# A change to a kernel

A Trainium2 kernel in raw Bass. Each change is traced through the code before it is run; then its result is given, and at the end why.

## The inputs

From the reference program:

~~~python
kernel_name = 'mk_decoder_preln_d2_seqx_r8_c795b5'
~~~

The reference program's inputs, by name, type and shape:

~~~text
x: float32 [4, 256, 256]
ctx_512: float32 [4, 512, 64]
L0_attn_q1_w: float32 [256, 256]
L0_attn_k1_w: float32 [256, 256]
L0_attn_q2_w: float32 [256, 256]
L0_attn_k2_w: float32 [256, 256]
L0_attn_v_w: float32 [256, 256]
L0_attn_o_w: float32 [256, 256]
L0_attn_lambda_param: float32 [16]
L0_xattn_Wq: float32 [2048, 256]
L0_xattn_w_kc_q: float32 [16, 128, 192]
L0_xattn_w_kc_kv: float32 [16, 128, 64]
L0_xattn_W_qr: float32 [16, 192, 64]
L0_xattn_W_kr: float32 [16, 64, 64]
L0_xattn_Wo: float32 [256, 2048]
L0_ffn_gate_weight: float32 [64, 256]
L0_ffn_inv_mapping: int32 [8, 8]
L0_ffn_mask_up_W: float32 [8, 256, 8]
L0_ffn_gate_W: float32 [8, 176, 256]
L0_ffn_gate_qa: float32 [8, 8, 8, 256]
L0_ffn_gate_qb: float32 [8, 8, 176, 8]
L0_ffn_gate_scale: float32 [8, 176]
L0_ffn_up_W: float32 [8, 176, 256]
L0_ffn_up_qa: float32 [8, 8, 8, 256]
L0_ffn_up_qb: float32 [8, 8, 176, 8]
L0_ffn_up_scale: float32 [8, 176]
L0_ffn_down_W: float32 [8, 256, 176]
L0_ffn_down_qa: float32 [8, 8, 8, 176]
L0_ffn_down_qb: float32 [8, 8, 256, 8]
L0_ffn_down_scale: float32 [8, 256]
L0_ffn_sh_gate_W: float32 [352, 256]
L0_ffn_sh_up_W: float32 [352, 256]
L0_ffn_sh_down_W: float32 [256, 352]
L1_attn_W_in: float32 [1024, 256]
L1_attn_conv_w: float32 [512, 1, 4]
L1_attn_conv_b: float32 [512]
L1_attn_W_out: float32 [256, 512]
L1_attn_W_mlp1: float32 [1024, 256]
L1_attn_W_mlp2: float32 [256, 1024]
L1_xattn_Wq: float32 [2048, 256]
L1_xattn_w_kc_q: float32 [16, 128, 192]
L1_xattn_w_kc_kv: float32 [16, 128, 64]
L1_xattn_W_qr: float32 [16, 192, 64]
L1_xattn_W_kr: float32 [16, 64, 64]
L1_xattn_Wo: float32 [256, 2048]
L1_ffn_w_gate: float32 [704, 256]
L1_ffn_w_up: float32 [704, 256]
L1_ffn_w_down: float32 [256, 704]
L1_ffn_up_reorder_index: int32 [256]
L1_ffn_down_reorder_index: int32 [704]
~~~

## The kernel

This version passes the check below. Parts that the changes do not touch are left out, as marked.

~~~python
from contextlib import ExitStack
import concourse.bass as bass
from concourse import mybir
P = 128
NB, S, D = 4, 256, 256
T = NB * S
TB = S // P
NT = T // P
KD = D // P
H = 16
HD = D // H
LC = 512
LT = LC // P
# ... lines 14 to 16 left out
DI, TAPS, MLP = 512, 4, 1024
XPAD = S + TAPS - 1
# ... lines 19 to 26 left out
NX, NE, MK, MR, MI, TOPK = 64, 8, 8, 8, 176, 6
ML = MI - P
MS = 352
ABSENT = -7.0
EXPERTS = 3
EGU, EQB, EGS, EQA, EDA, EDW, EDS, EXPERT = 0, 768, 1152, 1536, 1792, 1920, 2432, 2688
CQR, CKR, CKC, CWQ, CKV, CWO, CHUNK = 0, 768, 1024, 2048, 3072, 3328, 4352
# ... lines 34 to 39 stand in the diff
ALU = mybir.AluOpType
ACT = mybir.ActivationFunctionType
AX = mybir.AxisListType
RMAX = bass.bass_isa.ReduceOp.max
def carve(region, start, *dims, rows=P, base=0):
    n = 1
    for d in dims:
        n *= d
    ap = region[base:base + rows, start:start + n]
    names = ["a", "b", "c", "d"][:len(dims)]
    if len(dims) > 1:
        ap = ap.rearrange(f"p ({' '.join(names)}) -> p {' '.join(names)}",
                          **dict(zip(names[1:], dims[1:])))
    return ap
# ... lines 54 to 63 left out
def schedule():
    ev = []
    add = lambda *e: ev.append(e)
    n = NB * H
    def folds(layer, c, part):
        if part == 0:
            add("fold_n", layer, c)
        elif part == 1 and layer == 0:
            add("fold_l", c)
        elif part == 2 and layer == 0:
            add("fold_z", c)
        elif part in (1, 2):
            add("fold_y", c, part - 1)
        elif part == 3:
            add("fold_u", layer, c)
    add("norm", "A", 0)
    add("xt", "A", 0)
# ... lines 81 to 83 left out
    for i in range(n + 5):
        b, at = divmod(i, H)
# ... lines 86 to 98 left out
        if i >= 20 and (i - 20) % H == 0:
            add("a_out", (i - 20) // H)
            add("norm", "B", (i - 20) // H)
        if b + 1 < NB:
            if at == 2:
                add("norm", "A", b + 1)
            elif at == 5:
                add("xt", "A", b + 1)
# ... lines 107 to 112 left out
        if i < n and at in FOLDS_AT:
            folds(0, b, FOLDS_AT.index(at))
# ... lines 115 to 127 left out
    def latent(L):
        nxt = "CF"[L]
        def queries(p):
            b, g = divmod(p, H // 2)
            if L == 0:
                add("x_q", b, g)
            else:
                add("r_g", b, g, 0)
                if p >= 1:
# ... lines 137 to 148 stand in the diff
                add("x_turn", L, i - 3, 0)
                add("x_turn", L, i - 3, 1)
            if i < n:
                add("x_exp", L, i)
            if 1 <= i <= n:
                add("x_norm", L, i - 1)
            if i >= 6 and i % 2 == 0 and i - 6 < n:
                add("x_heads", L, (i - 6) // 2)
            p = i // 2 + ahead
            b, g = divmod(p, H // 2)
            if L == 0 and i % 2 == 1 and p < n // 2:
                add("x_q", b, g)
            if L == 1 and i % 2 == 1 and p <= n // 2:
                if p < n // 2:
                    add("r_g", b, g, 0)
                add("r_q", *divmod(p - 1, H // 2))
            if L == 1 and i % 2 == 0 and ahead < p <= n // 2:
                add("r_g", *divmod(p - 1, H // 2), 1)
            if i >= 21 and (i - 21) % H == 0:
                add("x_out", L, (i - 21) // H, 0)
            if i >= 22 and (i - 22) % H == 0:
                add("x_out", L, (i - 22) // H, 1)
                add("norm", nxt, (i - 22) // H)
            if i < n and i % H == H // 2 and i // H + 1 < NB:
                add("kv_turn", L, i // H + 1)
            if L == 1:
# ... lines 175 to 177 left out
    for b in range(NB):
        add("xt", "C", b)
    for part in ("m_gate", "m_wdt", "m_flat", "m_wt"):
        for b in range(NB):
            add(part, b)
    for b in range(NB + 1):
        if b < NB:
            add("m_sg", b)
# ... lines 186 to 192 stand in the diff
    for what, first in ((0, 0), (1, 2), (2, 4), (3, 11)):
        for c in range(FC):
            prepare[first + c // 3].append(("w_fetch", what, c))
    rest = [("w_dmax",), ("w_dall",)] + [("w_quant", 2, p) for p in range(4)]
    for k, e in enumerate(rest):
        prepare[5 + k].append(e)
    for a in range(2):
        rest = [("w_quant", a, p) for p in range(6)] + [("w_turn", a), ("w_gather", a, 0), ("w_gather", a, 1),
                                                        ("w_row", a)]
        for k, e in enumerate(rest):
# ... lines 203 to 210 stand in the diff
        if 2 <= i <= len(m) + 1:
            add("m_g", *m[i - 2])
        if i >= 4 and i % 2 == 0 and i - 4 < len(m):
            add("m_a2", *m[i - 4])
        if i >= 5:
            f, b = m[i - 5]
# ... lines 217 to 248 stand in the diff
    for i, es in forward.items():
        late.setdefault(i - (n + 7) if i >= n + 7 else i, []).extend(es)
    for i in sorted(late):
        for e in late[i]:
            add(*e)
    return ev
PE_STEPS = {"xt", "a_q", "a_k", "a_v", "a_scores", "a_turn", "a_heads", "a_out",
            "kv_turn", "fold_n", "fold_l", "fold_z", "fold_y", "fold_u",
            "m_gate", "m_wdt", "m_flat", "m_wt", "m_sg", "m_su", "m_sy", "m_wx", "m_xe", "m_a", "m_g", "m_a2",
            "m_y", "d_x", "d_z", "d_out", "d_m1", "d_m2",
            "w_count", "w_turn", "w_gather", "w_row", "f_xt", "f_sel", "f_g", "f_u", "f_t", "f_y",
            "x_q", "x_scores", "x_turn", "x_heads", "x_out", "r_g", "r_q"}
WIDE, TURN, HEADS, QUERIES, ANY = (0, 2), (2, 2), (4, 1), (5, 1), (6, 4)
RINGS = {n: ring for ring, names in (
    (WIDE, ("a_scores", "x_scores", "fold_y", "w_turn", "w_gather", "w_row")),
    (HEADS, ("a_heads", "x_heads")),
    (QUERIES, ("a_q", "a_k", "x_q", "r_g"))) for n in names}
# ... lines 266 to 272 left out
def decoder(nc, d, out):
# ... lines 274 to 278 left out
    for e in steps:
        if e[0] in PE_STEPS:
            if e[:2] in (("xt", "C"), ("xt", "E")) and e[2] == 0:
                attention = e[1] == "E"
# ... lines 283 to 286 left out
            ring = RINGS.get(e[0], TURN) if attention else ANY
# ... lines 288 to 291 left out
    norm_no = {e[1:]: n for n, e in enumerate(e for e in steps if e[0] == "norm")}
    xt_no = {e[1:]: n for n, e in enumerate(e for e in steps if e[0] == "xt")}
    with ExitStack() as ctx:
# ... lines 295 to 300 left out
        XT = sb("XT", [P, KD, T])
        ident = sb("ident", [P, P])
        work = sb("work", [P, 20 * 1024])
# ... lines 304 to 308 left out
        def view(e, *dims, rows=P, base=0):
            tensor, start = area(slot_of[e])
            return carve(psum[tensor], start, *dims, rows=rows, base=base)
# ... lines 312 to 325 left out
        side = sb("side", [P, 5 * 1024])
        a_QM = carve(side, 0, 2, 2, S)
        a_KT = carve(side, 1024, 2, S)
        x_KT = carve(side, 1536, 2, LC)
        staged = sb("staged", [P, 2, CHUNK])
        fold = sb("fold", [P, 10 * 1024])
        Z = carve(fold, 0, KD, H * DC)
        Y = carve(fold, 0, KD, H, DCQ)
        N = carve(fold, KD * H * DCQ, H, 2, DC, rows=QH)
        U = carve(fold, KD * H * DCQ + H * 2 * DC, H // 2, D)
# ... lines 336 to 340 left out
        r_cos = carve(work, 11776, 2, S, rows=QH)
        r_sin = carve(work, 12288, 2, S, rows=QH)
        r_M = carve(work, 12800, 2 * 2, 2, S, rows=QH)
        kv = carve(fold, 2048, NB * LT, DC)
        kv_m = carve(fold, 3072, NB * LT, DC)
        k_cos = carve(fold, 4096, LT, DC)
        k_sin = carve(fold, 4352, LT, DC)
# ... lines 348 to 354 stand in the diff
        m_pick = carve(fold, 4352, NE, P)
        m_gw = carve(fold, 5376, KD, NX)
        m_sel = carve(fold, 5504, NX, rows=NX)
        m_inv = carve(work, 17024, NX, rows=NX).bitcast(I32)
        lane = sb("lane", [P, 1])
        w_W = carve(work, 0, 2, FC, D)
        w_tmp = carve(work, 3072, FC, D)
        w_hit = carve_as(work, 4608, BF16, KD, D)
        w_Q = carve_as(fold, 8192, BF16, FC, D)
        w_QT = carve_as(fold, 8960, BF16, KD, FI)
        w_urow = carve(fold, 7168, D).bitcast(I32)
        w_iota = carve(fold, 7424, D)
        w_rows = [carve(side, FI * a, FI) for a in range(2)]
        w_in = [carve_as(side, 2560 + 704 * a, BF16, KD, FI) for a in range(2)]
        w_down = carve_as(side, 3968, BF16, FC, D)
        w_drow = carve(side, 4736, D)
# ... lines 371 to 378 left out
        ones16 = carve_as(side, 4992, BF16, P)
        ident16 = carve_as(side, 5056, BF16, P)
# ... lines 381 to 393 left out
        f_E = [carve(work, at, FI) for at in (19008, 19712, 14848)]
        f_s = sb("f_s", [P, 2, 3, NT])
        d_win = carve(work, 13312, KD, 2 * DI)
        d_wout = carve(work, 15360, DI // P, D)
        d_w1 = carve(work, 16384, KD, MLP)
        d_w2 = carve(work, 18432, MLP // P, D)
        d_conv = sb("d_conv", [P, DI // P, TAPS])
# ... lines 401 to 410 stand in the diff
        m_sc = carve(work, o, NT, NX + 2); o += 528
        m_rep = carve(work, o, NT, NX + 2); o += 528
        m_wd = carve(work, o, NT, NX); o += 512
        m_wdT = carve(work, o, T, rows=NX); o += 1024
        m_flat = carve(work, o, NT, NX); o += 512
        m_val = carve(work, o, NT, NX); o += 512
        m_ex = carve(work, o, NT, NX); o += 512
        m_w = carve(work, o, NT, NX); o += 512
        m_WT = carve(work, o, T); o += 1024
        m_t8 = carve(work, o, NT, 8); o += 64
        m_scal = carve(work, o, NT, NE); o += 64
        m_mx = carve(work, o, NT, NE); o += 64
        m_sum = carve(work, o, NT, NE); o += 64
        m_rsum = carve(work, o, NT, NE); o += 64
# ... lines 425 to 428 left out
        m_AW = carve(work, o, 2, S); o += 512
        m_SG = carve(work, o, 2, 2, S); o += 1024
        m_H = carve(work, o, 4, 2, S)
# ... lines 432 to 444 left out
        dve_step = sem("dve_step")
# ... lines 446 to 463 left out
        d_conv_ready = sem("d_conv_ready")
        d_silu_ready = sem("d_silu_ready")
        d_gated = sem("d_gated")
        d_added = sem("d_added")
        r_tables = sem("r_tables")
# ... lines 469 to 488 left out
        expert_loaded = [sem(f"expert_loaded{f}") for f in range(NE)]
# ... lines 490 to 503 left out
        def full(eng, e):
            eng.wait_ge(slot_full[slot_of[e]], use_of[e] + 1)
        def free(ins, e):
            ins.then_inc(slot_free[slot_of[e]], 1)
        def taken(eng, e):
            eng.wait_ge(slot_free[slot_of[e]], use_of[e] + 1)
        def kv_keys(b, half, t):
            return x_KT[DC * half:DC * half + DC, b % 2, :].rearrange("p (c t k) -> p c t k", t=2, k=P)[:, :, t, :]
# ... lines 512 to 514 left out
        def kv_slot(e, half):
            return view(e, LT // 2, P)[DC * half:DC * half + DC]
# ... lines 517 to 522 left out
        def _(sp):
# ... lines 524 to 554 left out
            for f in range(NE):
# ... lines 556 to 558 left out
                if f >= EXPERTS:
                    full(sp, ("m_y", f - EXPERTS, NB - 1))
# ... lines 561 to 563 left out
            sp.dma_start(d_wout, d["d_wout"]).then_inc(d_loaded, 16)
            sp.dma_start(d_w1, d["d_w1"]).then_inc(d_loaded, 16)
            sp.dma_start(d_w2, d["d_w2"]).then_inc(d_loaded, 16)
            sp.dma_start(d_conv[:, :, :], d["d_conv"]).then_inc(d_loaded, 16)
            sp.dma_start(d_bias[:, :], d["d_bias"]).then_inc(d_loaded, 16)
            full(sp, ("m_y", NE - 1, NB - 1))
            for c in range(4):
                if c >= 2:
                    full(sp, ("fold_u", 1, c - 2))
                sp.dma_start(staged[:, c % 2, :], d["chunks"][4 + c]).then_inc(chunk_loaded[1][c], 16)
                if c == 1:
                    sp.dma_start(r_cos, d["r_cos"]).then_inc(r_tables, 16)
                    sp.dma_start(r_sin, d["r_sin"]).then_inc(r_tables, 16)
            for b in range(NB):
                sp.wait_ge(x_done, TB * (b + 1))
                sp.dma_start(out[b].rearrange("(t p) d -> p t d", p=P), X[:, TB * b:TB * b + TB, :])\
                    .then_inc(out_stored, 16)
            sp.wait_ge(out_stored, 16 * NB)
        @block.gpsimd
        def _(pool):
            pool.memset(neg_half[:, :], -0.5).then_inc(half_set, 1)
# ... lines 585 to 587 left out
            def norm(e):
# ... lines 589 to 669 left out
                    full(pool, ("a_turn", i - 4))
                pool.tensor_tensor(a_A[:, i % 4], a_P[:, i % 3, :, 0, :],
                                   by_map(a_r, i)[:, :, 0].unsqueeze(2).to_broadcast([P, 2, S]), ALU.mult)\
                    .then_inc(a_scaled, 1)
            tail = {"rope": rope, "a_scale": a_scale, "w_start": w_start, "w_fetch": w_fetch, "w_dall": w_dall, "f_product": f_product_, "f_sum": f_sum, "f_add": f_add}
            for e in steps:
                if e[0] == "norm":
# ... lines 677 to 686 stand in the diff
                    pool.tensor_tensor(r_R[:, r], r_R[:, r], r_M[:, r], ALU.add).then_inc(r_ready, 1)
                if e[0] == "m_gate" and e[1] == 0:
                    for f in range(EXPERTS):
                        scale_expert(f)
                if e[0] == "m_y" and e[2] == NB - 1 and e[1] + EXPERTS < NE:
                    scale_expert(e[1] + EXPERTS)
        @block.scalar
        def _(act):
# ... lines 695 to 697 left out
            def xt(e):
                b = e[2]
                full(act, e)
                free(act.activation(XT[:, :, b * S:(b + 1) * S], view(e, KD, S), ACT.Copy), e)
            def a_q(e):
# ... lines 703 to 705 left out
                for m in range(2):
                    ins = act.activation(a_QM[:, e[1] % 2, m, :], view(e, S), ACT.Copy, scale=qmask[:, m:m + 1])
                free(ins, e)
            def a_v(e):
# ... lines 710 to 712 left out
                for t in range(TB):
                    dst = a_V[:, b % 2, t, :].rearrange("p (h c) -> p h c", c=32)[:, :, 0:HD]
                    src = view(e, TB, H, HD)[:, t]
                    ins = act.activation(dst, src, ACT.Copy)
                free(ins, e)
            def a_exp(e):
# ... lines 719 to 727 left out
                free(ins, scores)
            def a_turn(e):
                p, t = divmod(e[1], 2)
                full(act, e)
                free(act.activation(a_AT[:, 2 * p % 8:2 * p % 8 + 2, :, t * P:(t + 1) * P], view(e, 2, TB, P),
                                    ACT.Copy), e)
            def copy_to(dst, *dims, **kw):
                def f(e):
                    full(act, e)
                    free(act.activation(dst(e), view(e, *dims, **kw), ACT.Copy), e)
                return f
            def kv_turn(e):
                _, lay, b = e
                full(act, e)
                for t in range(2):
                    for half in range(2):
                        ins = act.activation(kv_keys(b, half, t), kv_slot(e, t), ACT.Copy)
                free(ins, e)
            def x_q(e):
                _, b, g = e
                full(act, e)
                free(act.activation(x_Q[:, (H // 2 * b + g) % PAIRS, :], view(e, S), ACT.Copy), e)
            def x_exp(e):
# ... lines 751 to 758 left out
                free(ins, scores)
            def x_turn(e):
                _, lay, i, a = e
                full(act, e)
                free(act.activation(turned(i, a), view(e, LT, P), ACT.Copy), e)
            def m_gate(e):
# ... lines 765 to 771 left out
                free(ins, e)
# ... lines 773 to 777 left out
            def m_su(e):
# ... lines 779 to 783 left out
                free(act.activation(m_SS[:, b % 2], view(g, 3, S), ACT.Silu), g)
            def m_wt(e):
                b = e[1]
                full(act, e)
                for half in range(2):
                    ins = act.activation(m_WT[NX * half:NX * half + NX, b * S:(b + 1) * S], view(e, S, rows=NX),
                                         ACT.Copy)
                free(ins, e)
# ... lines 792 to 806 stand in the diff
            def d_x(e):
                b = e[1]
                full(act, e)
                if b == 0:
# ... lines 811 to 825 stand in the diff
            def d_m1(e):
                _, b, half = e
                full(act, e)
                free(act.activation(d_M[:, b % 2, 4 * half:4 * half + 4, :], view(e, 4, S), ACT.Relu), e)
            def fold_y(e):
                _, c, a = e
                full(act, e)
                for h in range(2):
                    n = 4 * c + 2 * a + h
                    src = view(e, 2, 512)[:, h, 0:KD * DCQ].rearrange("p (k q) -> p k q", k=KD)
                    ins = act.activation(Y[:, :, n, :], src, ACT.Copy)
                free(ins, e)
            def w_turn(e):
                full(act, e)
                src = halfwords(e, KD, FC * P)[:, :, 0:FI]
                free(act.activation(w_QT, src, ACT.Copy), e)
            def w_gather(e):
# ... lines 843 to 845 left out
                free(act.activation(w_in[a][:, k, :].rearrange("p (a b) -> p a b", a=2), src, ACT.Copy), e)
            def f_xt(e):
                full(act, e)
                src = halfwords(e, KD, S)
                free(act.activation(f_XT[:, e[1] % 2], src, ACT.Copy), e)
            def f_silu_(e):
# ... lines 852 to 856 left out
                act.activation(f_SG[:, n % 2, :], f_G[:, n % 2, :], ACT.Silu).then_inc(f_silu, 1)
            def f_rescale(e):
                n = e[1]
                act.wait_ge(f_inverse, n + 1)
                act.activation(f_T[n % 3], f_T[n % 3], ACT.Copy, scale=f_s[:, 1, 2, n:n + 1]).then_inc(f_scaled, 1)
            def x_norm(e):
                _, lay, i = e
                if lay == 1:
                    act.wait_ge(x_inverted, i + 1)
                    for a in range(2):
                        ins = act.activation(x_P[:, i % 3, a, :], x_P[:, i % 3, a, :], ACT.Copy,
                                             scale=x_r[:, i % 4, a:a + 1])
                    ins.then_inc(x_norm_ready, 1)
            def f_t(e):
# ... lines 871 to 873 left out
                act.activation(f_TT[:, n % 2, 0:FC - 1, :], src[:, 0:FC - 1, :], ACT.Copy)
                free(act.activation(f_TT[0:FI - (FC - 1) * P, n % 2, FC - 1, :],
                                    src[0:FI - (FC - 1) * P, FC - 1, :], ACT.Copy), e)
            todo = {"xt": xt, "a_q": a_q, "a_v": a_v, "a_exp": a_exp, "a_turn": a_turn,
                    "kv_turn": kv_turn, "x_q": x_q, "r_q": x_q,
                    "fold_n": copy_to(lambda e: N[:, 4 * e[2]:4 * e[2] + 4], 4, 2, DC, rows=QH),
                    "fold_l": copy_to(lambda e: L, 4, DC),
# ... lines 881 to 887 stand in the diff
                    "f_silu": f_silu_, "f_rescale": f_rescale, "f_t": f_t, "x_norm": x_norm,
                    "m_wdt": copy_to(lambda e: m_wdT[:, e[1] * S:(e[1] + 1) * S], S, rows=NX),
                    "m_wt": m_wt,
                    "x_exp": x_exp, "x_turn": x_turn}
            for e in steps:
                if e[0] in todo:
# ... lines 894 to 900 stand in the diff
                dve.wait_ge(dve_step, chain[0])
            def norm(e):
                _, kind, b = e
                n = norm_no[(kind, b)]
                if kind in "GH":
                    for t in range(TB):
                        src = XN[:, TB * b + t, :]
                        ins = dve.scalar_tensor_tensor(out=d_J, in0=src, scalar=1.0, in1=src, op0=ALU.mult,
# ... lines 909 to 914 left out
                    if b >= 2:
                        full(dve, ("xt", kind, b - 2))
                    elif kind == "H":
                        full(dve, ("xt", "G", b + 2))
# ... lines 919 to 933 left out
            def a_k(e):
                full(dve, e)
                free(dve.tensor_copy(a_KT[:, e[1] % 2, :], view(e, S)), e)
            def a_heads(e):
                full(dve, e)
                free(dve.tensor_copy(a_OT[:, e[1] % 4, :], view(e, S)), e)
            def x_out(e):
# ... lines 941 to 943 left out
                free(dve.tensor_tensor(x, view(e, D), x, ALU.add), e)
# ... lines 945 to 969 left out
            def residual(e):
# ... lines 971 to 974 left out
                free(ins, e)
# ... lines 976 to 992 left out
            def x_heads(e):
                full(dve, e)
                free(dve.tensor_copy(x_C[:, e[2] % HEAD_PAIRS, :], view(e, S)), e)
# ... lines 996 to 1018 left out
            def spread(ap, b):
                return per_group(ap, b).unsqueeze(2).to_broadcast([P, TB * NE, MK])
            def m_flat_(e):
# ... lines 1022 to 1024 left out
                free(dve.tensor_copy(m_flat[:, ts, :], view(e, TB, NX)), e)
# ... lines 1026 to 1036 left out
                    .then_inc(m_w_ready, 1)
            def m_su(e):
                b = e[1]
                full(dve, e)
                taken(dve, ("m_sg", b))
                if b >= 2:
                    full(dve, ("m_sy", b - 2))
# ... lines 1044 to 1085 stand in the diff
                full(dve, e)
                for t in range(TB):
                    n = TB * b + t
                    ins = dve.scalar_tensor_tensor(out=X[:, n, :], in0=view(e, TB, D)[:, t],
                                                   scalar=m_scal[:, n, f:f + 1], in1=X[:, n, :],
                                                   op0=ALU.mult, op1=ALU.add)
                free(ins, e)
                taken(dve, e)
            def d_x(e):
# ... lines 1095 to 1114 stand in the diff
                n = XN[:, TB * b:TB * b + TB, :]
                free(dve.tensor_tensor(n, view(e, TB, D), n, ALU.add), e)
                taken(dve, e)
            def d_m2(e):
                b = e[1]
                xb = X[:, TB * b:TB * b + TB, :]
                link(dve.tensor_tensor(xb, xb, XN[:, TB * b:TB * b + TB, :], ALU.add))
                residual(e)
            def r_g(e):
# ... lines 1124 to 1128 left out
                if j >= 2 and a == 0:
                    full(dve, ("r_q", *divmod(j - 2, H // 2)))
# ... lines 1131 to 1134 left out
                for half in range(2):
                    ins = dve.tensor_tensor(r_M[:, n, half, :], q[:, 1 - half, :], r_sin[:, half, :], ALU.mult)
                free(ins, e)
            def over_range(s, b0, n, widest):
                link(dve.tensor_scalar(s[:, 1, b0:b0 + n], widest, 1.0 / FP8_MAX, TINY, ALU.mult, ALU.max))
                return dve.reciprocal(s[:, 2, b0:b0 + n], s[:, 1, b0:b0 + n])
# ... lines 1141 to 1147 left out
            def w_count(e):
# ... lines 1149 to 1160 left out
                free(dve.tensor_scalar(w_mask, view(e, D), 0.0, None, ALU.is_gt), e)
# ... lines 1162 to 1167 left out
            def w_scaled(a, part):
# ... lines 1169 to 1175 left out
                elif part == 0:
# ... lines 1177 to 1181 left out
                elif part == 1:
# ... lines 1183 to 1191 left out
            def w_quant(e):
                _, a, part = e
                w = w_W[:, 1 if a == 0 else 0]
                first = 1 if a == 2 else 3
                if part < first:
                    w_scaled(a, part)
                elif part == first:
                    exponents(w, w_tmp)
                elif part == first + 1:
# ... lines 1201 to 1204 left out
            def f_quant(e):
                _, b, part = e
                v = f_X[:, b % 2]
                if part == 0:
# ... lines 1209 to 1214 left out
                elif part == 1:
# ... lines 1216 to 1224 left out
            def dequantise(e, a, dst):
# ... lines 1226 to 1228 left out
                free(dve.scalar_tensor_tensor(out=dst[:, at], in0=view(e, FH), scalar=f_s[:, 0, 1, n:n + 1],
# ... lines 1230 to 1258 left out
                dve.tensor_tensor(f_TQ[:, n % 2, :], f_T[n % 3], f_E[n % 3], ALU.subtract).then_inc(f_rounded, 1)
            def f_y(e):
                n = e[1]
                full(dve, e)
                if n >= 2:
                    dve.wait_ge(x_done, n - 1)
                free(dve.scalar_tensor_tensor(out=f_Y[:, n % 2, :], in0=view(e, D), scalar=f_s[:, 1, 1, n:n + 1],
# ... lines 1266 to 1272 stand in the diff
                    "a_out": residual,
                    "x_scores": x_scores, "x_norm": x_norm, "x_heads": x_heads, "x_out": x_out}
            for e in steps:
                if e[0] in todo:
                    todo[e[0]](e)
        @block.tensor
        def _(pe):
            def group(o, pairs):
                for n, (l, r) in enumerate(pairs):
                    ins = pe.matmul(o, l, r, start=(n == 0), stop=(n == len(pairs) - 1))
                return ins
            def xt(e):
# ... lines 1285 to 1299 left out
            def a_in(w):
                def f(e):
                    b, g = divmod(e[1], 4)
                    if e[1] == 0:
                        pe.wait_ge(*((aq_weights, 16) if e[0] == "a_q" else (a_weights, 48)))
                        taken(pe, ("xt", "A", 0))
                    elif g == 0:
                        taken(pe, ("xt", "A", b))
# ... lines 1308 to 1315 left out
            def a_scores(e):
                i = e[1]
                p, t = divmod(i, 2)
# ... lines 1319 to 1357 left out
            def kv_turn(e):
                b = e[2]
                pe.wait_ge(kv_roped, b + 1)
                for c in range(LT // 2):
                    pair = kvr[:, LT * b + 2 * c:LT * b + 2 * c + 2, :].rearrange("p t d -> p (t d)")
                    ins = pe.transpose(view(e, LT // 2, P)[:, c], pair, ident[:, :])
# ... lines 1364 to 1382 left out
            def fold_z(e):
# ... lines 1384 to 1387 left out
                for h in range(4):
                    for k in range(KD):
                        ins = pe.matmul(o[:, k, h, :], wq[:, h, k * P:(k + 1) * P], L[:, h, :],
# ... lines 1391 to 1400 left out
            def x_q(e):
# ... lines 1402 to 1404 left out
                taken(pe, ("xt", "B", b))
                return group(view(e, S), [(Z[:, k, g * P:(g + 1) * P], batch(b)[:, k]) for k in range(KD)])
            def x_scores(e):
                _, lay, i = e
                p, t = divmod(i, 2)
                b, g = divmod(p, H // 2)
# ... lines 1411 to 1445 left out
            def m_gate(e):
                b = e[1]
                taken(pe, ("xt", "C", b))
# ... lines 1449 to 1489 left out
            def part(f, at, *dims, **kw):
                return carve(expert[:, f % EXPERTS, :], at, *dims, **kw)
            def m_wx(e):
# ... lines 1493 to 1496 left out
                for half in range(2):
                    rows = slice(NX * half, NX * half + NX)
                    ins = pe.matmul(view(e, 2, 512)[:, half], m_pick[rows, f, :],
                                    m_WT[rows, 512 * half:512 * half + 512], start=True, stop=True)
# ... lines 1501 to 1504 left out
                    rows = slice(NX * k, NX * k + NX)
                    ins = pe.matmul(view(e, 2, 512)[:, k, 0:S], m_mu[rows, f, :], m_WT[rows, b * S:(b + 1) * S],
                                    start=True, stop=True)
                return ins
            def m_a(e):
                _, f, b = e
# ... lines 1511 to 1522 stand in the diff
                        pe.matmul(o[c], gu[:, k, c, :], m_XE[:, i % 3, k, :], start=(k == 0), stop=False)
                taken(pe, ("m_a", f, b))
                for c in range(2):
                    rows = slice(64 * c, 64 * c + 64)
                    pe.matmul(o[c], qb[rows, c, :], m_AW[rows, i % 2, :], start=False, stop=True)
# ... lines 1528 to 1546 stand in the diff
                                 for c in range(2)])
                return ins
            def wide_in(w, at):
                def f(e):
                    b = e[1]
                    c0 = at(e)
                    for c in range(4):
# ... lines 1554 to 1557 left out
            def d_x(e):
                taken(pe, ("xt", "G", e[1]))
                pe.wait_ge(d_loaded, 96)
                return wide_in(d_win, lambda e: 0)(e)
            def d_out(e):
                b = e[1]
                pe.wait_ge(d_gated, b + 1)
                for t in range(TB):
                    ins = group(view(e, TB, D)[:, t], [(d_C[:, b % 2, c, t * P:(t + 1) * P], d_wout[:, c, :])
                                                       for c in range(DI // P)])
                return ins
            def d_m1(e):
                taken(pe, ("xt", "H", e[1]))
                return wide_in(d_w1, lambda e: 4 * e[2])(e)
            def d_m2(e):
                b = e[1]
                taken(pe, ("d_m1", b, 1))
# ... lines 1575 to 1578 left out
            def fold_y(e):
# ... lines 1580 to 1588 left out
            def r_g(e):
                _, b, g, a = e
                if b == 0:
                    taken(pe, ("fold_y", g // 2, g % 2))
                taken(pe, ("xt", "E", b))
                o = view(e, 2, S, rows=QH)
                for half in range(2):
                    ins = group(o[:, half, :], [(Y[:, k, 2 * g + a, half * QH:(half + 1) * QH], batch(b)[:, k])
                                                for k in range(KD)])
                return ins
            def r_q(e):
# ... lines 1600 to 1602 left out
                for a in range(2):
                    ins = group(view(e, S, rows=DC, base=DC * a),
                                [(N[:, 2 * g + a, half, :], r_R[:, 2 * (j % 2) + a, half, :]) for half in range(2)])
# ... lines 1606 to 1648 left out
            def hidden(e):
                name, n, x = e
                a = 0 if name == "f_g" else 1
                b, t = divmod(n, TB)
# ... lines 1653 to 1672 left out
            todo = {"w_count": w_count, "w_turn": w_turn, "w_gather": w_gather, "w_row": w_row, "f_xt": f_xt,
                    "f_sel": f_sel, "f_g": hidden, "f_u": hidden, "f_t": f_t, "f_y": f_y,
                    "d_x": d_x, "d_z": wide_in(d_win, lambda e: 4), "d_out": d_out, "d_m1": d_m1, "d_m2": d_m2,
                    "fold_y": fold_y, "r_g": r_g, "r_q": r_q,
                    "m_gate": m_gate, "m_wdt": m_wdt, "m_flat": m_flat, "m_wt": m_wt, "m_sg": shared_in(m_sgw),
                    "m_su": shared_in(m_suw), "m_sy": m_sy, "m_wx": m_wx, "m_xe": m_xe, "m_a": m_a, "m_g": m_g, "m_a2": m_a2,
                    "m_y": m_y,
                    "xt": xt, "a_q": a_in(a_wq), "a_k": a_in(a_wk), "a_v": a_v, "a_scores": a_scores, "a_turn": a_turn,
# ... lines 1681 to 1683 left out
            for e in steps:
                if e[0] in PE_STEPS:
                    s = slot_of[e]
                    for before in switch.get(e, ()):
# ... lines 1688 to 1691 left out
def host_layout(i):
# ... lines 1693 to 1703 left out
    for n, w1, w2 in (("a_wq", "L0_attn_q1_w", "L0_attn_q2_w"), ("a_wk", "L0_attn_k1_w", "L0_attn_k2_w")):
        w = np.stack([f(w1).T.reshape(D, H, HD), f(w2).T.reshape(D, H, HD)], axis=2)
        a[n] = rows(w.reshape(D, 2 * D), KD).reshape(P, KD, 4, P)
    a["a_wv"] = rows(f("L0_attn_v_w").T, KD)
    wo = np.zeros((4, 4, 32, D), np.float32)
    wo[:, :, :HD, :] = f("L0_attn_o_w").T.reshape(4, 4, HD, D)
# ... lines 1710 to 1722 left out
    a["r_cos"], a["r_sin"] = (w.T.reshape(2, QH, S).transpose(1, 0, 2) for w in (cos, sin))
    chunks = np.zeros((8, P, CHUNK), np.float32)
    for lay in range(2):
        w = {n: f(f"L{lay}_xattn_{n}") for n in ("Wq", "w_kc_q", "w_kc_kv", "W_qr", "W_kr", "Wo")}
# ... lines 1727 to 1729 left out
        wo = w["Wo"].T.reshape(H, KH, D).transpose(1, 0, 2)
# ... lines 1731 to 1734 left out
        for c in range(4):
            h = slice(4 * c, 4 * c + 4)
            for at, v in ((CQR, qr), (CKR, kr), (CKC, kc), (CWQ, wq), (CKV, kvw), (CWO, wo)):
                part = v[:, h].reshape(v.shape[0], -1)
                chunks[4 * lay + c, :part.shape[0], at:at + part.shape[1]] = part
    a["chunks"] = chunks
    a["d_win"] = rows(f("L1_attn_W_in").T, KD)
    a["d_wout"] = rows(f("L1_attn_W_out").T, DI // P)
    a["d_w1"] = rows(f("L1_attn_W_mlp1").T, KD)
    a["d_w2"] = rows(f("L1_attn_W_mlp2").T, MLP // P)
    a["d_conv"] = rows(f("L1_attn_conv_w").reshape(DI, TAPS), DI // P)
    a["d_bias"] = f("L1_attn_conv_b").reshape(DI // P, P).T
    a["lanes"] = np.arange(D, dtype=np.float32).reshape(KD, P).T
    a["iota"] = np.broadcast_to(np.arange(D, dtype=np.float32), (P, D))
    a["f_uidx"] = np.asarray(i["L1_ffn_up_reorder_index"], np.int32)
    a["f_ucol"] = a["f_uidx"].reshape(KD, P).T
    dcol = np.zeros(FC * P, np.int32)
    dcol[:FI] = np.asarray(i["L1_ffn_down_reorder_index"], np.int32)
    a["f_dcol"] = dcol.reshape(FC, P).T
    a["f_didx"] = np.asarray(i["L1_ffn_down_reorder_index"], np.int32).reshape(FI, 1)
    a["f_gate"], a["f_up"] = f("L1_ffn_w_gate"), f("L1_ffn_w_up")
    a["f_down"] = f("L1_ffn_w_down").T
# ... lines 1757 to 1761 left out
    a["m_gw"] = rows(q["gate_weight"].T, KD)
    mu = np.zeros((KD, NX, NE, P), np.float32)
    pick = np.zeros((2, NX, NE, P), np.float32)
    for e in range(NE):
        mu[:, MK * e:MK * (e + 1), e, :] = q["mask_up_W"][e].T.reshape(MK, KD, P).transpose(1, 0, 2)
        for k in range(MK):
            for half in (0, 64):
                pick[:, MK * e + k, e, half + MR * k:half + MR * (k + 1)] = 1.0
    mu, pick = mu.reshape(P, NE, P), pick.reshape(P, NE, P)
    a["m_mu"], a["m_pick"] = mu, pick
    ex = np.zeros((NE, P, EXPERT), np.float32)
    for e in range(NE):
        gu = np.zeros((D, 3, P), np.float32)
        gu[:, 0, :] = q["gate_W"][e].T[:, :P]
        gu[:, 1, :] = q["up_W"][e].T[:, :P]
        gu[:, 2, :ML] = q["gate_W"][e].T[:, P:]
        gu[:, 2, 64:64 + ML] = q["up_W"][e].T[:, P:]
# ... lines 1779 to 1789 left out
        qa = np.concatenate([q["gate_qa"][e].reshape(64, D).T, q["up_qa"][e].reshape(64, D).T], axis=1)
        ex[e, :, EQA:EDA] = rows(qa, KD).reshape(P, -1)
        da = q["down_qa"][e].reshape(64, MI).T
        ex[e, :, EDA:EDA + 64] = da[:P]
        ex[e, :ML, EDA + 64:EDW] = da[P:]
        dw = q["down_W"][e].T
# ... lines 1796 to 1801 left out
    for n, w in (("m_sgw", "sh_gate_W"), ("m_suw", "sh_up_W")):
        wide = np.zeros((D, 3 * P), np.float32)
        wide[:, :MS] = q[w].T
        a[n] = rows(wide, KD)
    wide = np.zeros((3 * P, D), np.float32)
    wide[:MS] = q["sh_down_W"].T
# ... lines 1808 to 1822 left out
~~~

## The check

Each version is built for the chip and then run in the instruction-level simulator with its race detector on. The run must end, and the outputs must be finite and agree with the reference within bounds. A version can fail by a data race, a semaphore race, a deadlock, NaN or inf, wrong values, a read of memory that it has not written, or a refusal by the build. The simulator fills memory that was never written with NaN and refuses most reads of bytes that still belong to an earlier tile.

## Change 1, to the kernel above

~~~diff
--- before.py
+++ after.py
@@ -34,6 +34,8 @@
 HEAD_PAIRS = H // 2 + 2
 FOLDS_AT = (7, 9, 11, 15)
 AHEAD, PAIRS = (2, 3), 4
+ORDER = [(f, b) for f in range(6) for b in range(4)] + [(f, b) for b in range(4) for f in (6, 7)]
+PLACE = {e: i for i, e in enumerate(ORDER)}
 F32 = mybir.dt.float32
 BF16 = mybir.dt.bfloat16
 I32 = mybir.dt.int32
@@ -137,12 +139,13 @@
                     add("r_q", *divmod(p - 1, H // 2))
                 add("r_g", b, g, 1)
         ahead = AHEAD[L]
-        for b in range(NB):
-            add("xt", "BE"[L], b)
+        add("xt", "BE"[L], 0)
         add("kv_turn", L, 0)
         for p in range(ahead):
             queries(p)
         for i in range(n + 7):
+            if i % H == 4 and i // H + 1 < NB:
+                add("xt", "BE"[L], i // H + 1)
             if i < n:
                 add("x_scores", L, i)
             if 3 <= i < n + 3:
@@ -186,7 +189,12 @@
             add("m_su", b)
         if b >= 1:
             add("m_sy", b - 1)
-    m = [(f, b) for f in range(NE) for b in range(NB)]
+    m = ORDER
+    inner = {31: [("norm", "G", 0)], 32: [("xt", "G", 0), ("d_x", 0)],
+             33: [("d_z", 0), ("norm", "G", 1), ("d_conv", 0, 0)],
+             34: [("xt", "G", 1), ("d_x", 1), ("d_conv", 0, 1)],
+             35: [("d_z", 1), ("d_silu", 0), ("norm", "G", 2), ("d_conv", 1, 0)],
+             36: [("xt", "G", 2), ("d_x", 2), ("d_out", 0), ("norm", "H", 0), ("d_conv", 1, 1), ("d_silu", 1)]}
     prepare = {i: [] for i in range(len(m) + 5)}
     prepare[0].append(("w_start",))
     prepare[1].append(("w_count",))
@@ -203,8 +211,8 @@
             prepare[11 + 10 * a + k].append(e)
     for i in range(len(m) + 5):
         if i < len(m):
-            if i % NB == 0:
-                add("m_wx", i // NB)
+            if m[i][1] == 0:
+                add("m_wx", m[i][0])
             add("m_xe", *m[i])
         if 1 <= i <= len(m):
             add("m_a", *m[i - 1])
@@ -217,32 +225,23 @@
             add("m_y", f, b)
             if f == NE - 1:
                 add("norm", "D", b)
-        for e in prepare[i]:
+        for e in prepare[i] + inner.get(i, []):
             add(*e)
-    for b in range(NB):
-        add("norm", "G", b)
-    for t in range(NB + 3):
-        if t < NB:
-            add("xt", "G", t)
-            add("d_x", t)
-            add("d_z", t)
-        if 1 <= t < NB + 1:
-            folds(1, t - 1, 0)
-        if 1 <= t <= NB:
-            add("d_out", t - 1)
-            add("norm", "H", t - 1)
-        if 1 <= t < NB + 1:
-            folds(1, t - 1, 1)
-        if 1 <= t < NB + 1:
-            folds(1, t - 1, 2)
-        if 2 <= t < NB + 2:
-            add("xt", "H", t - 2)
-            add("d_m1", t - 2, 0)
-            add("d_m1", t - 2, 1)
-            add("d_m2", t - 2)
-            add("norm", "E", t - 2)
-        if 1 <= t < NB + 1:
-            folds(1, t - 1, 3)
+    rest = [("d_z", 2), ("norm", "G", 3), ("d_conv", 2, 0), ("d_out", 1), ("norm", "H", 1), ("d_conv", 2, 1),
+            ("d_silu", 2), ("xt", "H", 0), ("d_m1", 0, 0), ("d_m1", 0, 1), ("fold", 0, 0), ("fold", 0, 1),
+            ("xt", "G", 3), ("d_x", 3), ("d_conv", 3, 0), ("fold", 0, 2), ("fold", 0, 3),
+            ("d_m2", 0), ("norm", "E", 0), ("d_z", 3), ("d_conv", 3, 1), ("d_silu", 3), ("fold", 1, 0), ("fold", 1, 1),
+            ("xt", "H", 1), ("d_m1", 1, 0), ("d_m1", 1, 1), ("d_out", 2), ("norm", "H", 2),
+            ("fold", 1, 2), ("fold", 1, 3), ("d_m2", 1), ("norm", "E", 1), ("fold", 2, 0), ("fold", 2, 1),
+            ("xt", "H", 2), ("d_m1", 2, 0), ("d_m1", 2, 1), ("d_out", 3), ("norm", "H", 3),
+            ("fold", 2, 2), ("fold", 2, 3), ("d_m2", 2), ("norm", "E", 2), ("fold", 3, 0), ("fold", 3, 1),
+            ("xt", "H", 3), ("d_m1", 3, 0), ("d_m1", 3, 1), ("fold", 3, 2), ("fold", 3, 3),
+            ("d_m2", 3), ("norm", "E", 3)]
+    for e in rest:
+        if e[0] == "fold":
+            folds(1, *e[1:])
+        else:
+            add(*e)
     latent(1)
     tokens(NB - 1, 0)
     late = {}
@@ -348,7 +347,7 @@
         L = carve(fold, 5632, 4, DC)
         expert = carve(staged[:, :, :].rearrange("p a b -> p (a b)"), 0, EXPERTS, EXPERT)
         m_mu = carve(fold, KD * H * DCQ, NE, P)
-        m_WX = carve(fold, 0, 2, T)
+        m_WX = carve(fold, 0, 3, T)
         m_sgw = carve(fold, 2048, KD, 3 * P)
         m_suw = carve(fold, 2816, KD, 3 * P)
         m_sdw = carve(fold, 3584, 3, D)
@@ -401,10 +400,11 @@
         d_bias = sb("d_bias", [P, DI // P])
         o = 0
         d_N = carve(work, o, 2 * TB, D); o += 1024
-        d_J = carve(work, o, D); o += 256
         d_XP = carve(work, o, 2, DI // P, XPAD); o += 2 * DI // P * XPAD
-        d_C = carve(work, o, 2, DI // P, S); o += 2048
-        d_Z = carve(work, o, 2, DI // P, S); o += 2048
+        d_C = carve(work, o, 2, DI // P, S)
+        d_Z = [carve(side, 1408, DI // P, S), carve(work, 11640, DI // P, S)]
+        d_J = carve(work, 12664, D)
+        o = 7448
         d_M = carve(work, o, 2, MLP // P, S); o += 4096
         o = 0
         m_E = carve(work, o, NT, NX); o += 512
@@ -677,10 +677,10 @@
                     norm(e)
                 if e[0] in tail:
                     tail[e[0]](e)
-                if e[0] == "d_z":
+                if e[0] == "d_silu":
                     b = e[1]
                     pool.wait_ge(d_silu_ready, b + 1)
-                    pool.tensor_tensor(d_C[:, b % 2], d_C[:, b % 2], d_Z[:, b % 2], ALU.mult).then_inc(d_gated, 1)
+                    pool.tensor_tensor(d_C[:, b % 2], d_C[:, b % 2], d_Z[b % 2], ALU.mult).then_inc(d_gated, 1)
                 if e[0] == "r_g":
                     r = 2 * (e[2] % 2) + e[3]
                     taken(pool, e)
@@ -792,15 +792,15 @@
             def m_wx(e):
                 f = e[1]
                 full(act, e)
-                if f >= 2:
-                    taken(act, ("m_a2", f - 2, NB - 2))
-                free(act.activation(m_WX[:, f % 2, :], view(e, T), ACT.Copy), e)
+                if f >= 3:
+                    taken(act, ("m_a2", f - 3, NB - 2))
+                free(act.activation(m_WX[:, f % 3, :], view(e, T), ACT.Copy), e)
             def m_g(e):
                 _, f, b = e
-                i = NB * f + b
+                i = PLACE[f, b]
                 full(act, e)
                 if i >= 2:
-                    taken(act, ("m_g", *divmod(i - 2, NB)))
+                    taken(act, ("m_g", *ORDER[i - 2]))
                 g0, _, g2 = gate_up(e)
                 act.activation(m_SG[:, i % 2, 0, :], g0, ACT.Silu)
                 act.activation(m_SG[0:ML, i % 2, 1, :], g2[0:ML], ACT.Silu).then_inc(m_silu_ready, 1)
@@ -811,15 +811,17 @@
                     act.wait_ge(m_pads, 1)
                     act.wait_ge(d_loaded, 96)
                 if b >= 2:
-                    act.wait_ge(d_conv_ready, b - 1)
+                    act.wait_ge(d_conv_ready, DI // P * (b - 1))
                 free(act.activation(d_XP[:, b % 2, :, TAPS - 1:XPAD], view(e, DI // P, S), ACT.Copy), e)
             def d_z(e):
                 b = e[1]
                 full(act, e)
                 if b >= 2:
                     act.wait_ge(d_gated, b - 1)
-                free(act.activation(d_Z[:, b % 2], view(e, DI // P, S), ACT.Silu), e)
-                act.wait_ge(d_conv_ready, b + 1)
+                free(act.activation(d_Z[b % 2], view(e, DI // P, S), ACT.Silu), e)
+            def d_silu(e):
+                b = e[1]
+                act.wait_ge(d_conv_ready, DI // P * (b + 1))
                 for c in range(DI // P):
                     ins = act.activation(d_C[:, b % 2, c, :], d_C[:, b % 2, c, :], ACT.Silu, bias=d_bias[:, c:c + 1])
                 ins.then_inc(d_silu_ready, 1)
@@ -881,7 +883,7 @@
                     "fold_z": copy_to(lambda e: Z[:, :, 4 * DC * e[1]:4 * DC * (e[1] + 1)], KD, 4 * DC),
                     "fold_u": copy_to(lambda e: U[:, 2 * e[2]:2 * e[2] + 2, :], 2, D),
                     "m_gate": m_gate, "m_flat": m_flat, "m_su": m_su, "m_wx": m_wx, "m_g": m_g,
-                    "d_x": d_x, "d_z": d_z, "d_m1": d_m1, "fold_y": fold_y,
+                    "d_x": d_x, "d_z": d_z, "d_silu": d_silu, "d_m1": d_m1, "fold_y": fold_y,
                     "w_turn": w_turn, "w_gather": w_gather,
                     "w_row": copy_to(lambda e: w_rows[e[1]], FI),
                     "f_xt": f_xt, "f_sel": copy_to(lambda e: f_XS[:, e[1] % 2], KD, S),
@@ -894,7 +896,7 @@
                     todo[e[0]](e)
         @block.vector
         def _(dve):
-            chain = [0]
+            chain, tap = [0], {}
             def link(ins):
                 chain[0] += 1
                 ins.then_inc(dve_step, 1)
@@ -1044,42 +1046,42 @@
                 free(dve.tensor_tensor(m_HS[:, b % 2], view(e, 3, S), m_SS[:, b % 2], ALU.mult), e)
             def m_xe(e):
                 _, f, b = e
-                i = NB * f + b
+                i = PLACE[f, b]
                 full(dve, e)
                 if i >= 3:
-                    full(dve, ("m_g", *divmod(i - 3, NB)))
+                    full(dve, ("m_g", *ORDER[i - 3]))
                 free(dve.tensor_tensor(m_XE[:, i % 3], view(e, 2, 512)[:, :, 0:S], XT[:, :, b * S:(b + 1) * S],
                                        ALU.add), e)
             def m_a(e):
                 _, f, b = e
-                i = NB * f + b
+                i = PLACE[f, b]
                 full(dve, e)
                 if b == 0:
                     taken(dve, ("m_wx", f))
                 if i >= 2:
-                    full(dve, ("m_g", *divmod(i - 2, NB)))
-                free(dve.tensor_tensor(m_AW[:, i % 2, :], view(e, S), m_WX[:, f % 2, b * S:(b + 1) * S], ALU.mult), e)
+                    full(dve, ("m_g", *ORDER[i - 2]))
+                free(dve.tensor_tensor(m_AW[:, i % 2, :], view(e, S), m_WX[:, f % 3, b * S:(b + 1) * S], ALU.mult), e)
             def m_g(e):
                 _, f, b = e
-                i = NB * f + b
+                i = PLACE[f, b]
                 full(dve, e)
                 if i == 0:
                     link(dve.memset(m_H[32:64, :, 1, :], 0.0))
                 dve.wait_ge(m_silu_ready, i + 1)
                 if i >= 4:
-                    full(dve, ("m_y", *divmod(i - 4, NB)))
+                    full(dve, ("m_y", *ORDER[i - 4]))
                 _, g1, g2 = gate_up(e)
                 dve.tensor_tensor(m_H[:, i % 4, 0, :], g1, m_SG[:, i % 2, 0, :], ALU.mult)
                 free(dve.tensor_tensor(m_H[0:ML, i % 4, 1, :], g2[64:64 + ML], m_SG[0:ML, i % 2, 1, :],
                                        ALU.mult), e)
             def m_a2(e):
-                _, f, b0 = e
                 full(dve, e)
                 for j in range(2):
-                    b = b0 + j
+                    i = PLACE[e[1:]] + j
+                    f, b = ORDER[i]
                     rows = slice(64 * j, 64 * j + 64)
-                    ins = dve.tensor_tensor(m_H[64:P, (NB * f + b) % 4, 1, :], view(e, S)[rows],
-                                            m_WX[rows, f % 2, b * S:(b + 1) * S], ALU.mult)
+                    ins = dve.tensor_tensor(m_H[64:P, i % 4, 1, :], view(e, S)[rows],
+                                            m_WX[rows, f % 3, b * S:(b + 1) * S], ALU.mult)
                 free(ins, e)
             def m_y(e):
                 _, f, b = e
@@ -1095,20 +1097,27 @@
                 b = e[1]
                 if b == 0:
                     dve.memset(d_XP[:, :, :, 0:TAPS - 1].rearrange("p a b c -> p (a b) c"), 0.0).then_inc(m_pads, 1)
-                taken(dve, e)
-                if b >= 2:
-                    full(dve, ("d_out", b - 2))
-                for c in range(DI // P):
-                    link(dve.tensor_scalar(d_C[:, b % 2, c, :], d_XP[:, b % 2, c, 0:S], d_conv[:, c, 0:1], None,
-                                           ALU.mult))
-                for j in range(1, TAPS):
+            def d_conv_(e):
+                _, b, half = e
+                if half == 0:
+                    taken(dve, ("d_x", b))
+                    if b >= 2:
+                        full(dve, ("d_out", b - 2))
+                for j in (0, 1) if half == 0 else (2, 3):
                     for c in range(DI // P):
-                        ins = dve.scalar_tensor_tensor(out=d_C[:, b % 2, c, :], in0=d_XP[:, b % 2, c, j:j + S],
-                                                       scalar=d_conv[:, c, j:j + 1], in1=d_C[:, b % 2, c, :],
-                                                       op0=ALU.mult, op1=ALU.add)
-                        if j < TAPS - 1 or c < DI // P - 1:
-                            link(ins)
-                ins.then_inc(d_conv_ready, 1)
+                        x, w = d_XP[:, b % 2, c, j:j + S], d_conv[:, c, j:j + 1]
+                        if j == 0:
+                            ins = dve.tensor_scalar(d_C[:, b % 2, c, :], x, w, None, ALU.mult)
+                        else:
+                            dve.wait_ge(dve_step, tap[b, j - 1, c])
+                            ins = dve.scalar_tensor_tensor(out=d_C[:, b % 2, c, :], in0=x, scalar=w,
+                                                           in1=d_C[:, b % 2, c, :], op0=ALU.mult, op1=ALU.add)
+                        if j == TAPS - 1:
+                            ins.then_inc(d_conv_ready, 1)
+                        else:
+                            chain[0] += 1
+                            tap[b, j, c] = chain[0]
+                            ins.then_inc(dve_step, 1)
             def d_out(e):
                 b = e[1]
                 full(dve, e)
@@ -1266,7 +1275,7 @@
                                               in1=w_drow, op0=ALU.mult, op1=ALU.mult), e)
             todo = {"w_count": w_count, "w_dmax": w_dmax, "w_quant": w_quant, "f_quant": f_quant, "f_g": f_g,
                     "f_u": f_u, "f_scale": f_scale, "f_exponent": f_exponent, "f_round": f_round, "f_y": f_y,
-                    "d_x": d_x, "d_out": d_out, "d_m2": d_m2, "r_g": r_g,
+                    "d_x": d_x, "d_conv": d_conv_, "d_out": d_out, "d_m2": d_m2, "r_g": r_g,
                     "m_gate": m_gate, "m_flat": m_flat_, "m_su": m_su, "m_xe": m_xe, "m_a": m_a, "m_g": m_g,
                     "m_a2": m_a2, "m_y": m_y, "m_sy": residual,
                     "norm": norm, "a_k": a_k, "a_heads": a_heads, "a_scores": a_scores, "a_inverse": a_inverse, "a_mix": a_mix,
@@ -1511,12 +1520,12 @@
                 if b == 0:
                     pe.wait_ge(expert_loaded[f], 16)
                     pe.wait_ge(expert_scaled, 2 * (f + 1))
-                i = NB * f + b
+                i = PLACE[f, b]
                 taken(pe, ("m_xe", f, b))
                 return group(view(e, S), [(part(f, EQA, KD, P)[:, k, :], m_XE[:, i % 3, k, :]) for k in range(KD)])
             def m_g(e):
                 _, f, b = e
-                i = NB * f + b
+                i = PLACE[f, b]
                 gu, qb, o = part(f, EGU, KD, 3, P), part(f, EQB, 3, P), gate_up(e)
                 for c in range(2):
                     for k in range(KD):
@@ -1528,19 +1537,19 @@
                 return group(o[2], [(gu[:, k, 2, :], m_XE[:, i % 3, k, :]) for k in range(KD)] +
                              [(qb[:, 2, :], m_AW[:, i % 2, :])])
             def m_a2(e):
-                _, f, b0 = e
-                w = part(f, EDA, 2, 64)
-                for b in (b0, b0 + 1):
+                pair = [ORDER[PLACE[e[1:]] + j] for j in range(2)]
+                for f, b in pair:
                     taken(pe, ("m_g", f, b))
                 for c, n in enumerate((P, ML)):
-                    for j in range(2):
+                    for j, (f, b) in enumerate(pair):
+                        w = part(f, EDA, 2, 64)
                         ins = pe.matmul(view(e, S, rows=64, base=64 * j), w[0:n, c, :],
-                                        m_H[0:n, (NB * f + b0 + j) % 4, c, :], start=(c == 0), stop=(c == 1))
+                                        m_H[0:n, PLACE[f, b] % 4, c, :], start=(c == 0), stop=(c == 1))
                 return ins
             def m_y(e):
                 _, f, b = e
-                i = NB * f + b
-                taken(pe, ("m_a2", f, b - b % 2))
+                i = PLACE[f, b]
+                taken(pe, ("m_a2", *ORDER[i - i % 2]))
                 for t in range(TB):
                     ins = group(view(e, TB, D)[:, t],
                                 [(m_H[:, i % 4, c, t * P:(t + 1) * P], part(f, EDW, 2, D)[:, c, :])
~~~

### Trace

1. The hunks in diff order.
- `ORDER`/`PLACE`: experts 0 to 5 run one at a time, then 6 and 7 alternate by batch. PLACE gives the ring index.
- `latent`: `xt` of B/E for b=1..3 moves to i=4, 20, 36 (XT, TURN slots).
- MoE loop and `inner`: `norm G`, `xt G`, `d_x`, `d_z`, `d_conv` and `d_silu` are laid into steps 31 to 36.
- `m_wx` is added where m[i][1]==0.
- `rest`: the tail of the d block as a hand-ordered list.
- `m_WX` goes from 2 to 3 slots, fold 0..3072.
- d buffers: d_XP at 1024, d_C at 3096, d_Z in side 1408 and work 11640, d_J at 12664.
- Pool: the gating product moves from `d_z` to `d_silu`.
- ACT: `m_wx` waits f-3. `d_x` and `d_silu` count `d_conv_ready` in fours, and `d_silu` is its own step.
- DVE: m_* indices use PLACE. `d_conv_` is split in halves, with a `tap` dictionary on `dve_step`.
- PE: `m_a`, `m_g`, `m_a2`, `m_y` use PLACE.

2. m_WX. Slot 2 covers fold 2048..3072, over m_sgw (2048..2816) and the start of m_suw (2816..3584). Could a shared-expert matmul still read them? The first write is f=2, behind `full(act, e)` of `m_wx 2`. PE issues that after every `m_sg` and `m_su`, and matmuls complete in program order by the Trainium skill's TensorE page. The weights are dead. Reuse: f=3 waits for `taken(m_a2, 0, 2)`, f=6 for (3,2), f=7 for (4,2). All these keys lie in the unpaired part of ORDER at even indices (2, 14, 18), so they exist.

3. ORDER indices. i=24 is (6,0), 25 is (7,0), 31 is (7,3). `m_a2` is added for even i-4, so keys 24, 26, 28, 30 are (6,0) to (6,3), each covering (6,b) and (7,b). `m_y(7,2)`: i=29, `ORDER[29-1]` is (6,2), an existing key. m_H row i%4 matches in DVE and PE. Experts 6 and 7 use slots 0 and 1 of staged. Their loads wait on `m_y(3,3)` and `m_y(4,3)`, PE steps 20 and 24, while `m_a(7,0)` is at step 26. No cycle there. `m_y(7,3)` is still last, so the chunk loads wait correctly.

4. The moved `xt`. For L=0, b=1 comes at i=4 and the first `x_q` of b=1 (p=8) at i=13. For L=1, `r_g` of b=1 comes at i=11. `norm C 1` comes at i=38. Each producer precedes its users.

5. Overlap of the d block with the MoE. d_N (0..1024) lies over w_W, and d_C (3096..5144) over w_tmp and w_hit. The last `prepare` item is at 11+10+9=30, and `norm G 0` is at 31. DVE reads of w_W are earlier on the same engine, with the `link` wait in norm G 0 between them and its write of d_N, and PE reads of w_hit precede `xt G 0`. `m_WT` begins at 5152, just past d_C's end. X of batch 0 is finished by `m_y(7,0)`, i=25, step 30; batch 1 at 32 against `norm G 1` at 33; batch 2 at 34 against 35. XT batch 0 is overwritten after `norm G 0` on DVE, itself behind `m_xe(7,0)`. Lines 425 to 428 are left out, so whether m_H ends before 11640 is not printed.

6. Convolution. `d_conv(0,0)` runs j=0 for four c, each stored in tap, then j=1 waits `tap[b,0,c]`. Half 1 waits the j=1 and j=2 values. The last tap increments `d_conv_ready` four times per batch. `d_silu(b)` waits 4(b+1), and `d_x(b)` waits 4(b-1) for b>=2. The counts agree.

7. The d_N ring. It has two batch slots, and norm on DVE guards them by
`if b >= 2: full(dve, ("xt", kind, b - 2))` and `elif kind == "H": full(dve, ("xt", "G", b + 2))`.
So H0 waits `xt G 2`, H1 waits `xt G 3`, G2 waits `xt G 0`, G3 waits `xt G 1`. Does the new order keep each awaited transpose reachable?
- G2: `xt G 0` is at step 32. Reachable.
- H0 at step 36: `xt G 2` stands earlier in the same list. Reachable.
- G3 in `rest`: `xt G 1` is at 34. Reachable.
- H1 is the fifth entry of `rest`. `xt G 3` comes later, after `xt H 0`, `d_m1 0 0`, `d_m1 0 1`, `fold 0 0`, `fold 0 1`. It needs following per engine.

8. Queues from the start of `rest`.
- DVE: norm G3, d_conv(2,0), d_out 1, norm H1, d_conv(2,1).
- ACT: d_z 2, d_silu 2, xt H 0, d_m1 0 0.
- PE: d_z 2, d_out 1, xt H 0, d_m1 0 0, then xt G 3.
DVE stops in norm H1 until slot_full counts `xt G 3`. PE can issue `xt H 0`, since H0 was normalised at step 36. It then stops in `taken(pe, ("xt", "H", e[1]))` of `d_m1 0 0`, which needs ACT's copy of `xt H 0`. ACT has `d_silu 2` in front, at `act.wait_ge(d_conv_ready, DI // P * (b + 1))`, that is 12. Batches 0 and 1 gave 8. The other four come from the j=3 taps of `d_conv(2,1)`, which DVE issues only after norm H1.
The ring closes: DVE on PE, PE on ACT, ACT on DVE.

9. Can anything else meet these waits? slot_full is a per-slot use count at `use_of[e] + 1`, and earlier uses of that slot leave it one short. `d_conv_ready` has no other printed increment. `late` and `forward` are applied in or after `latent(1)` and do not reorder these entries. Pool sits outside the ring and cannot release it. In the old order H1 came at t=2 and `xt G 3` at t=3, with `xt H 0`, `d_m1` and `d_m2` between. That is the same reversed order.

10. Correction to step 9: the old order had the same reversal, so what matters is whether the ring closed there. At old t=2, ACT met `d_z 2` with its conv wait, but DVE's convolution sat in `d_x 2`, before norm H 1. ACT therefore passed to `xt H 0` and `d_m1`, and PE needed DVE only for `norm E`-side work and `d_m2`, whose PSUM slot is one of four. PE could reach `xt G 3` while DVE waited. In the new order `d_conv(2,1)` is placed behind norm H 1, and that closes the ring.

11. Weighing. Indices, m_WX slots, taps and buffer lifetimes hold on the printed lines. The three-engine wait in step 8 depends on no timing, as each engine issues its queue in order. No earlier certain fault was found; the layout behind the left-out lines is only a possible race. The forecast is a hang at norm H 1, d_silu 2 and d_m1 0 0.

Verdict before the run: it deadlocks (chance of passing: 5 in 100).

### Result

The version failed with a data race.

~~~text
RaceCondition: Single-core race (core 0)
WRITE(work) without proper synchronization with prior op WRITE(work) which is Activation instruction #809, but this WRITE is only synchronized with Activation instructions through #807. The current op is SDMA packets on HWDGE queue of SP (qSPDynamicHW) engines 0,1,2,3,4,5,6,7,8,9,10,11,12,13,14,15 (#44 on engine 0).
Prior Instruction I-2259 : ACT Activation wait:S[slot_full7]>=50 out=[dt.float32@work_set+11640:[[20480, 128], [1, 1024]]] in=[dt.float32@banks2_3_set:[[1024, 128], [1, 1024]], 0, 1, 0] func=ActivationFunctionType.Silu  update:S[slot_free7]++1
Current Instruction I-113 :  SP DMACopy out=[dt.float32@work_set+11776:[[20480, 96], [1, 512]]] in=[dt.float32@in_r_cos_set:[[512, 96], [1, 512]]] queue=qSPDynamicHW mode=Copy oob_is_err=True cce_op=AluOpType.bypass single_packet=False ant_dge_precooked=True  update:S[r_tables]+=16
~~~

## Trying a fix

The Activation write #809 is a Silu over `work` 11640 to 12664: `d_Z[1]`, which the change put there. The SP DMA writes `r_cos`, 11776 to 12288. Its only earlier gate for that range is the full of `m_y(7,3)`, which orders neither `d_z 1` nor the later `d_z 3` before it. `r_sin`, 12288 to 12800, also lies under `d_Z[1]` and under `d_J` from 12664. Both table loads therefore need the last gating, and `r_sin` the last norm H too. One PE event gives both: `xt H 3` follows `d_out 3`, which waits `d_gated` 4, and reads norm H 3. Taking it after chunk 3 holds up no chunk. Separately, the cycle of step 8 stands behind this race; `d_conv(2,1)` must precede norm H 1.

~~~diff
--- before.py
+++ after.py
@@ -228,5 +228,5 @@
         for e in prepare[i] + inner.get(i, []):
             add(*e)
-    rest = [("d_z", 2), ("norm", "G", 3), ("d_conv", 2, 0), ("d_out", 1), ("norm", "H", 1), ("d_conv", 2, 1),
+    rest = [("d_z", 2), ("norm", "G", 3), ("d_conv", 2, 0), ("d_out", 1), ("d_conv", 2, 1), ("norm", "H", 1),
             ("d_silu", 2), ("xt", "H", 0), ("d_m1", 0, 0), ("d_m1", 0, 1), ("fold", 0, 0), ("fold", 0, 1),
             ("xt", "G", 3), ("d_x", 3), ("d_conv", 3, 0), ("fold", 0, 2), ("fold", 0, 3),
@@ -572,5 +572,6 @@
                     full(sp, ("fold_u", 1, c - 2))
                 sp.dma_start(staged[:, c % 2, :], d["chunks"][4 + c]).then_inc(chunk_loaded[1][c], 16)
-                if c == 1:
+                if c == 3:
+                    full(sp, ("xt", "H", NB - 1))
                     sp.dma_start(r_cos, d["r_cos"]).then_inc(r_tables, 16)
                     sp.dma_start(r_sin, d["r_sin"]).then_inc(r_tables, 16)
~~~

The table loads now follow every `d_Z[1]` and `d_J` access, and the chunks needed by the folds are issued before that wait, so SP closes no ring. With `d_conv(2,1)` ahead of norm H 1, `d_silu 2` can pass, then `xt H 0`, and PE reaches `xt G 3` without DVE. The risk is a further overlap or norm wait in left-out lines, which the first fault may have hidden. A pass is more likely than not. Chance of passing: 72 in 100.

The patched version passed the check.

The run confirms the two edits together (the patched version was not run on a chip). The table move cures the race and gives up the earlier load of both tables. The new place of `d_conv(2,1)` was not tested alone. "must precede norm H 1" is too strong: placing `("xt", "G", 3)` before `("norm", "H", 1)` would also open the ring. The forecast's cover of `d_J` likely holds, but it rests partly on left-out lines of norm.

## Why change 1 failed

The rule comes from the code and the message: a DMA issued by one engine and another engine's write to the same bytes need a wait between them. Before the change the d block's scratch buffers ended at 7448 + 4096 = 11544, below the tables. A chip would not be safe from this (not run): the table load could overwrite `d_Z[1]` before Pool reads it for batch 1, or `d_z 1` could overwrite a loaded table. `d_z 3` would overwrite the tables too, before `r_g` reads them, once the ring of step 8 is opened; with the ring in place it is never reached. For the ring: engines issue in order, so waits that close a circle never end.

The trace in hindsight. Step 5 went wrong. It compared the new d addresses with w_W, w_tmp, w_hit and m_WT, and for 11640 asked only where m_H ends. It never set `d_Z` or `d_J = carve(work, 12664, D)` beside `r_cos = carve(work, 11776, 2, S, rows=QH)`. No step visited SP's `if c == 1:` loads. Step 11's statement that buffer lifetimes hold is therefore false, and so is its view that a race could come only from the layout behind the left-out lines: both carves and the loads are printed.

The ring of waits in step 8 stands on the printed lines, but no run showed it: the race was reported first, and the patched version places `("d_conv", 2, 1)` before `("norm", "H", 1)`, so it does not have that ring. Step 9's remark that the old order had the same reversal is true, and step 10 rightly adds that the ring did not close there.

To carry over. When a change moves a scratch buffer inside a shared region, compare its new range with every carve of that region, DMA-filled tables included. For each overlap, check that whatever writes the bytes next, a DMA or an engine, is ordered after every earlier write and read of them, on whichever engine those run.
